# Two routed expert FFN passes around a decay-scan attention layer

A Trainium2 kernel in raw Bass, and a series of changes to it. Each change is traced through the code, then its result is given.

`X` stays in SBUF while each of two FFN passes walks four batches, each in 11 steps of three expert pairs with two 512-token chunks per pair. The sync queue loads the weight pairs and the routing weights, the scalar and Pool queues split each pair into `hi_w` and `lo_w`, the tensor queue forms three hi/lo products, and the vector queue gates and weights the hidden units. Normalisation and routing of the next batch run inside the current batch's steps through the banks `S0` and `S1`. Between the passes an attention loop projects k, v and r, scans over tokens, normalises over the whole batch and adds its result to `X`. Every cross-engine edge is a semaphore count, some with a starting credit, kept as use numbers such as `PASS_USES` and, on every queue but sync, by `Count` objects.

## The inputs

The reference program's inputs, by name, type and shape:

~~~text
L0_attn_x: float32 [4, 1024, 256]
L0_attn_Wr: float32 [256, 256]
L0_attn_Wk: float32 [256, 256]
L0_attn_Wv: float32 [256, 256]
L0_attn_Wo: float32 [256, 256]
L0_attn_decay: float32 [256]
L0_attn_gn_weight: float32 [256]
L0_attn_gn_bias: float32 [256]
L0_ffn_router_w: float32 [64, 256]
L0_ffn_gate_up_proj: float32 [64, 128, 256]
L0_ffn_down_proj: float32 [64, 256, 64]
L0_ffn_shared_gate_w: float32 [64, 256]
L0_ffn_shared_up_w: float32 [64, 256]
L0_ffn_shared_down_w: float32 [256, 64]
L0_ffn_shared_expert_gate_w: float32 [1, 256]
~~~

## The kernel

This version passes the check below.

~~~python
from contextlib import ExitStack, contextmanager
import concourse.bass as bass
from concourse import mybir
F32 = mybir.dt.float32
F32R = mybir.dt.float32r
ALU = mybir.AluOpType
ACT = mybir.ActivationFunctionType
AX_X = mybir.AxisListType.X
P = 128
D = 256
KC = D // P
B, T = 4, 1024
TILES = T // P
CH = 512
CHUNKS = T // CH
E, I, TOPK = 64, 64, 8
COLS = E + 1
PAIRS = E // 2 + 1
SLOTS = 3
STEPS = PAIRS // SLOTS
PAIR_W = 4 * P + D
SEAM = STEPS - 1
ROUTE = TILES
EPS = 1e-5
GOLD = 16
FIRST_PRODUCTS = ((0, 0), (0, 1), (1, 0))
assert PAIRS == STEPS * SLOTS and ROUTE < SEAM
SPLIT_CREDIT = SLOTS
DOWN_CREDIT = 4
WEIGHTED_CREDIT = 2 * SLOTS
HIDDEN_CREDIT = 1
PROJ_CREDIT = 2
class Count:
    def __init__(self, start=0):
        self.base, self.off = start, 0
    def at(self, more=0):
        return self.base + (self.off + more) if self.off + more else self.base
    def up(self):
        self.off += 1
        return self.at()
@contextmanager
def counted_loop(eng, times, counts, per):
    before = [(c.base, c.off) for c in counts]
    with eng.Fori(0, times) as i:
        for c, (base, off), k in zip(counts, before, per):
            c.base, c.off = base + i * k + off, 0
        yield i
        for c, k in zip(counts, per):
            assert c.off == k, (c.off, k)
    for c, (base, off), k in zip(counts, before, per):
        c.base, c.off = base, off + times * k
def build(nc, x, w_pairs, w_router, w_attn, decay, gn, eye, pos, out):
    with ExitStack() as ctx:
        def sb(name, shape, dt=F32):
            return ctx.enter_context(nc.sbuf_tensor(name, shape, dt))
        def bank(name):
            return ctx.enter_context(nc.psum_tensor(name, [P, CH], F32))
        def sem(name):
            return ctx.enter_context(nc.semaphore(name))
        X = sb("X", [P, B * TILES, D])
        raw_w = sb("raw_w", [P, SLOTS, PAIR_W])
        hi_w = sb("hi_w", [P, SLOTS, PAIR_W], F32R)
        lo_w = sb("lo_w", [P, SLOTS, PAIR_W], F32R)
        hi_z = sb("hi_z", [P, 2, KC, T], F32R)
        lo_z = sb("lo_z", [P, 2, KC, T], F32R)
        weight_b = sb("weight_b", [P, SLOTS, T])
        hid = sb("hid", [P, 2, CH])
        hi_h = sb("hi_h", [P, 2, CH], F32R)
        lo_h = sb("lo_h", [P, 2, CH], F32R)
        ffn_o = sb("ffn_o", [P, KC, T])
        z = sb("z", [P, D])
        zt = sb("zt", [P, KC, P])
        bn6 = sb("bn6", [P, 6])
        relay = sb("relay", [P, 1])
        mv = sb("mv", [P, 2])
        mean = sb("mean", [P, TILES])
        ve = sb("ve", [P, TILES])
        rstd = sb("rstd", [P, TILES])
        mhalf = sb("mhalf", [P, TILES])
        logit = sb("logit", [P, TILES, COLS])
        row_max = sb("row_max", [P, TILES])
        ex = sb("ex", [P, TILES, COLS])
        top = sb("top", [P, TILES, TOPK])
        rest = sb("rest", [P, TILES, E])
        tot = sb("tot", [P, TILES])
        rtot = sb("rtot", [P, TILES])
        comb = sb("comb", [P, TILES, COLS])
        comb_t = sb("comb_t", [COLS, T])
        ident = sb("ident", [P, P])
        router = sb("router", [P, KC, COLS])
        hi_a = sb("hi_a", [P, 4, KC, D], F32R)
        lo_a = sb("lo_a", [P, 4, KC, D], F32R)
        r_s = sb("r_s", [P, KC, T])
        k_s = hid
        state = sb("state", [P, KC, T])
        scale = sb("scale", [P, KC, T])
        inv = sb("inv", [P, KC, T])
        hi_n = sb("hi_n", [P, KC, T], F32R)
        lo_n = sb("lo_n", [P, KC, T], F32R)
        ones = sb("ones", [P, 1])
        mean_w = sb("mean_w", [P, P])
        par = sb("par", [P, 3, KC])
        bn24 = sb("bn24", [P, 4, 6])
        gstat = sb("gstat", [P, 8])
        aff = sb("aff", [P, 2, KC])
        O = [[bank(f"O{m}{c}") for c in range(CHUNKS)] for m in range(KC)]
        G, U, S0, S1 = bank("G"), bank("U"), bank("S0"), bank("S1")
        comb_d = nc.dram_tensor("comb_scratch", (2, COLS, T), F32).ap()
        raw_a = state[:, :, :].rearrange("p k t -> p (k t)")
        pos_b = r_s[:, 0, :]
        x_in = [sem(f"x_in{b}") for b in range(B)]
        consts_in = [sem(f"consts_in{i}") for i in range(7)]
        w_in = [sem(f"w_in{i}") for i in range(SLOTS)]
        weight_in = [sem(f"weight_in{i}") for i in range(SLOTS)]
        w_hi, w_split = sem("w_hi"), sem("w_split")
        gate_done, up_done, down_done = sem("gate_done"), sem("up_done"), sem("down_done")
        silu_done, gated, weighted, hid_hi, hidden = (sem(n) for n in ("silu_done", "gated", "weighted", "hid_hi", "hidden"))
        out0_done, out1_done = sem("out0_done"), sem("out1_done")
        s0_full, s0_used, s1_full, s1_used = (sem(n) for n in ("s0_full", "s0_used", "s1_full", "s1_used"))
        mean_done = sem("mean_done")
        var_done, rstd_done, z_done, z_hi = sem("var_done"), sem("rstd_done"), sem("z_done"), sem("z_hi")
        ex_in, ex_done, comb_done, comb_out = (sem(n) for n in ("ex_in", "ex_done", "comb_done", "comb_out"))
        dve_link, act_link = sem("dve_link"), sem("act_link")
        mem_set, exponent_set = sem("mem_set"), sem("exponent_set")
        k_full, v_full, r_full = sem("k_full"), sem("v_full"), sem("r_full")
        k_copied, k_scaled, kv_done, r_copied, r_scaled = (sem(n) for n in ("k_copied", "k_scaled", "kv_done", "r_copied", "r_scaled"))
        part_done, avg_done, group_var, group_rstd, spread_done, affine, normed, n_split, wo_done, added = (
            sem(n) for n in ("part_done", "avg_done", "group_var", "group_rstd", "spread_done", "affine", "normed", "n_split", "wo_done", "added"))
        a_hi, a_lo, table_done, table_in, decay_done = sem("a_hi"), sem("a_lo"), sem("table_done"), sem("table_in"), sem("decay_done")
        stored = sem("stored")
        PREP = TILES + 1
        PASS_USES = PREP + (B - 1) * (PREP + 2) + 2
        S0_AT = [0, PASS_USES + B * TILES]
        S1_AT = [0, PASS_USES]
        UNITS = 2 * SLOTS
        def walk_pass(eng, ps, prepare, block):
            prepare(ps)
            with eng.Fori(0, B - 1) as b:
                block(ps, b, False)
            block(ps, B - 1, True)
        blk = nc.Block()
        block_ctx = ctx.enter_context(blk)
        @block_ctx.sync
        def _(sp):
            sp.dma_start(X[:, 0:TILES, :], x[0].rearrange("(t p) c -> p t c", p=P)).then_inc(x_in[0], GOLD)
            sp.dma_start(ident[:], eye).then_inc(consts_in[0], GOLD)
            sp.dma_start(router[:], w_router).then_inc(consts_in[1], GOLD)
            for b in range(1, B):
                sp.dma_start(X[:, b * TILES:(b + 1) * TILES, :],
                             x[b].rearrange("(t p) c -> p t c", p=P)).then_inc(x_in[b], GOLD)
            def load_w(pair, n, p):
                sp.wait_ge(w_split, n + 1)
                sp.dma_start(raw_w[:, p, :], w_pairs[pair]).then_inc(w_in[p], GOLD)
            def step(ps, b, j, seam=False, final=False):
                s = (ps * B + b) * STEPS + j
                for p in range(SLOTS):
                    n = s * SLOTS + p
                    if not (seam and p > 0):
                        load_w(j * SLOTS + p + 2, n + 2, (p + 2) % SLOTS)
                    elif not final:
                        load_w(p - 1, n + 2, p - 1)
                    if p == 0 and isinstance(j, int) and j == 0:
                        sp.wait_ge(comb_out, GOLD * (ps * B + b + 1))
                    sp.wait_ge(weighted, 2 * n + 2)
                    par_b = (ps * B + b) % 2
                    for half in range(2):
                        e = E if (seam and p == SLOTS - 1) else (j * SLOTS + p) * 2 + half
                        sp.dma_start(weight_b[half * I:(half + 1) * I, p, :],
                                     comb_d[bass.ds(par_b, 1), bass.ds(e, 1), :].rearrange("o e t -> (o e) t").to_broadcast([I, T])).then_inc(weight_in[p], GOLD)
            def block(ps, b, last):
                step(ps, b, 0)
                with sp.Fori(1, SEAM) as j:
                    step(ps, b, j)
                step(ps, b, SEAM, True, last and ps == 1)
            load_w(0, 0, 0)
            load_w(1, 1, 1)
            sp.dma_start(raw_a, w_attn).then_inc(consts_in[2], GOLD)
            sp.dma_start(pos_b, pos.to_broadcast([P, T])).then_inc(consts_in[3], GOLD)
            sp.dma_start(par[:, 0, :], decay).then_inc(consts_in[4], GOLD)
            sp.dma_start(par[:, 1:3, :], gn).then_inc(consts_in[5], GOLD)
            for ps in range(2):
                walk_pass(sp, ps, lambda ps: None, block)
        @block_ctx.gpsimd
        def _(pool):
            pool.sem_inc(w_split, SPLIT_CREDIT)
            pool.sem_inc(down_done, DOWN_CREDIT)
            pool.sem_inc(weighted, WEIGHTED_CREDIT)
            pool.sem_inc(hidden, HIDDEN_CREDIT)
            pool.sem_inc(kv_done, PROJ_CREDIT)
            pool.memset(mhalf[:], -0.5).then_inc(exponent_set, 1)
            pool.wait_ge(exponent_set, 1)
            def rstd_of(j, n, tiles):
                tiles.off += n
                pool.wait_ge(var_done, tiles.at())
                pool.tensor_tensor(rstd[:, bass.ds(j, n)], ve[:, bass.ds(j, n)], mhalf[:, 0:n], ALU.pow).then_inc(rstd_done, 1)
            def split_lo(s, p):
                n = s * SLOTS + p
                pool.wait_ge(w_hi, n + 1)
                pool.tensor_tensor(lo_w[:, p, :], raw_w[:, p, :], hi_w[:, p, :].bitcast(F32),
                                   ALU.subtract).then_inc(w_split, 1)
            rst = Count()
            def split_ahead(s, p):
                split_lo(s + (p + 2) // SLOTS, (p + 2) % SLOTS)
            def prepare(ps):
                rstd_of(0, TILES, rst)
            def step(s, final=False):
                for p in range(SLOTS):
                    if not final or p + 2 < SLOTS:
                        split_ahead(s, p)
            def block(ps, b, last):
                s0 = (ps * B + b) * STEPS
                if not last:
                    with counted_loop(pool, TILES, [rst], [1]) as j:
                        rstd_of(j, 1, rst)
                        step(s0 + j)
                    for j in range(TILES, SEAM):
                        step(s0 + j)
                else:
                    with pool.Fori(0, SEAM) as j:
                        step(s0 + j)
                step(s0 + SEAM, final=last and ps == 1)
                if ps == 1:
                    pool.wait_ge(s0_used, uses_after(0, ps, b, last))
                    pool.wait_ge(s1_used, uses_after(1, ps, b, last))
                    pool.dma_start(out[bass.ds(b, 1), :, :].rearrange("o (t p) c -> p (o t) c", p=P),
                                   X[:, bass.ds(b * TILES, TILES), :]).then_inc(stored, GOLD)
            def uses_after(which, ps, b, last):
                at = (S0_AT if which == 0 else S1_AT)[ps] + PREP
                return at + (B - 1) * (PREP + 2) + 2 if last else at + (b + 1) * (PREP + 2)
            def pool_pass(ps):
                prepare(ps)
                with counted_loop(pool, B - 1, [rst], [TILES]) as b:
                    block(ps, b, False)
                block(ps, B - 1, True)
            split_lo(0, 0)
            split_lo(0, 1)
            pool_pass(0)
            with counted_loop(pool, B, [rst], [TILES]) as b:
                rstd_of(0, TILES, rst)
                for i in range(4):
                    c, m = divmod(i, KC)
                    q = b * 4 + i
                    pool.wait_ge(k_copied, q + 1)
                    if i == 0:
                        pool.wait_ge(table_done, 2 * KC)
                    pool.tensor_tensor(k_s[:, i % 2, :], k_s[:, i % 2, :], inv[:, m, c * CH:(c + 1) * CH],
                                       ALU.mult).then_inc(k_scaled, 1)
                    pool.wait_ge(r_copied, q + 1)
                    rs = r_s[:, m, c * CH:(c + 1) * CH]
                    pool.tensor_tensor(rs, rs, scale[:, m, c * CH:(c + 1) * CH], ALU.mult).then_inc(r_scaled, 1)
                pool.wait_ge(group_var, b + 1)
                pool.tensor_tensor(gstat[:, 6:7], gstat[:, 5:6], mhalf[:, 0:1], ALU.pow).then_inc(group_rstd, 1)
            pool_pass(1)
            pool.wait_ge(stored, B * GOLD)
        @block_ctx.scalar
        def _(act):
            zc = Count()
            ec = Count()
            def split_hi(s, p):
                n = s * SLOTS + p
                act.wait_ge(w_in[p], GOLD * (s + 1))
                act.wait_ge(down_done, 2 * n)
                nc.scalar.activation(hi_w[:, p, :], raw_w[:, p, :], ACT.Copy).then_inc(w_hi, 1)
            def silu(s, p, c):
                u = s * UNITS + 2 * p + c
                act.wait_ge(gate_done, u + 1)
                act.wait_ge(hidden, u)
                nc.scalar.activation(hid[:, c, :], G[:], ACT.Silu).then_inc(silu_done, 1)
            def high_z(zp, j, s0_at):
                act.wait_ge(s0_full, s0_at + 1)
                nc.scalar.activation(hi_z[:, zp, :, bass.ds(j * P, P)],
                                     S0[:, 0:D].rearrange("p (k t) -> p k t", k=KC), ACT.Copy).then_inc(z_hi, 1)
            def exps():
                k = ec.up()
                act.wait_ge(ex_in, k + k)
                nc.scalar.activation(ex[:], ex[:], ACT.Exp).then_inc(ex_done, 1)
            def store_comb(k, s0_at, s1_at):
                act.wait_ge(s0_used, s0_at + 1)
                act.wait_ge(s1_used, s1_at + 1)
                act.dma_start(comb_d[bass.ds(k % 2, 1)].rearrange("o e t -> (o e) t"), comb_t[:]).then_inc(comb_out, GOLD)
            def out_copy(k_block, c, s1_before):
                act.wait_ge(down_done, DOWN_CREDIT + 2 * PAIRS * (k_block + 1) - (1 - c))
                act.wait_ge(s1_full, s1_before)
                nc.scalar.activation(ffn_o[:, 0, c * CH:(c + 1) * CH], O[0][c][:], ACT.Copy, scale=0.5).then_inc(out0_done, 1)
            def step(s, final=False, side=None):
                for p in range(SLOTS):
                    silu(s, p, 0)
                    silu(s, p, 1)
                    if side and p == 1:
                        side()
                    if not final or p + 2 < SLOTS:
                        split_hi(s + (p + 2) // SLOTS, (p + 2) % SLOTS)
            def s1_before_seam(ps, b, last):
                at = S1_AT[ps] + PREP
                if last:
                    return at + (B - 1) * (PREP + 2)
                return at + b * (PREP + 2)
            def block(ps, b, last):
                k = ps * B + b
                s0 = k * STEPS
                if not last:
                    s0_at = S0_AT[ps] + PREP + b * (PREP + 2)
                    with act.Fori(0, TILES) as j:
                        step(s0 + j, side=lambda: high_z((b + 1) % 2, j, s0_at + j))
                    step(s0 + ROUTE, side=exps)
                    store_comb(k + 1, s0_at + TILES, S1_AT[ps] + PREP + b * (PREP + 2) + TILES)
                    for j in range(ROUTE + 1, SEAM):
                        step(s0 + j)
                else:
                    with act.Fori(0, SEAM) as j:
                        step(s0 + j)
                step(s0 + SEAM, final=last and ps == 1)
                for c in range(CHUNKS):
                    out_copy(k, c, s1_before_seam(ps, b, last))
            def prepare(ps):
                with act.Fori(0, TILES) as j:
                    high_z(0, j, S0_AT[ps] + j)
                exps()
                store_comb(0, S0_AT[ps] + TILES, S1_AT[ps] + TILES)
            def act_pass(ps):
                prepare(ps)
                with counted_loop(act, B - 1, [ec], [1]) as b:
                    block(ps, b, False)
                block(ps, B - 1, True)
            act.wait_ge(consts_in[4], GOLD)
            nc.scalar.activation(par[:, 0, :], par[:, 0, :], ACT.Sigmoid).then_inc(act_link, 1)
            act.wait_ge(decay_done, 1)
            nc.scalar.activation(par[:, 0, :], par[:, 0, :], ACT.Ln).then_inc(act_link, 1)
            act.wait_ge(act_link, 2)
            act.wait_ge(consts_in[3], GOLD)
            for m in range(KC):
                nc.scalar.activation(scale[:, m, :], pos_b, ACT.Exp, scale=par[:, 0, m:m + 1]).then_inc(table_in, 1)
            act.wait_ge(consts_in[2], GOLD)
            nc.scalar.activation(hi_a[:].rearrange("p w k n -> p (w k n)"), raw_a, ACT.Copy).then_inc(a_hi, 1)
            split_hi(0, 0)
            split_hi(0, 1)
            act_pass(0)
            with act.Fori(0, B) as b:
                with act.Fori(0, TILES) as j:
                    high_z(b % 2, j, PASS_USES + b * TILES + j)
                for i in range(4):
                    c, m = divmod(i, KC)
                    q = b * 4 + i
                    act.wait_ge(k_full, q + 1)
                    act.wait_ge(kv_done, q + 1)
                    nc.scalar.activation(k_s[:, i % 2, :], O[0][i % 2][:], ACT.Copy).then_inc(k_copied, 1)
                    act.wait_ge(r_full, q + 1)
                    if i == 0:
                        act.wait_ge(part_done, b * 1)
                    nc.scalar.activation(r_s[:, m, c * CH:(c + 1) * CH], (G if i % 2 == 0 else U)[:],
                                         ACT.Sigmoid).then_inc(r_copied, 1)
                act.wait_ge(affine, b + 1)
                for m in range(KC):
                    nc.scalar.activation(state[:, m, :], state[:, m, :], ACT.Identity, bias=aff[:, 1, m:m + 1],
                                         scale=aff[:, 0, m:m + 1]).then_inc(normed, 1)
            act_pass(1)
        @block_ctx.vector
        def _(dve):
            link = Count()
            vc = Count()
            zc = Count()
            rc = Count()
            def linked(ins):
                ins.then_inc(dve_link, 1)
                dve.wait_ge(dve_link, link.up())
            def stats(t, j):
                linked(nc.vector.bn_stats(bn6[:], X[:, bass.ds(t, 1), :].rearrange("p o c -> p (o c)")))
                nc.vector.tensor_copy(relay[:], bn6[:, 0:1])
                linked(nc.vector.bn_aggr(mv[:], bn6[:]))
                nc.vector.tensor_copy(mean[:, bass.ds(j, 1)], mv[:, 0:1]).then_inc(mean_done, 1)
                nc.vector.tensor_scalar(ve[:, bass.ds(j, 1)], mv[:, 1:2], EPS, None, ALU.add).then_inc(var_done, 1)
            def normalise(t, j, s0_at):
                dve.wait_ge(rstd_done, vc.at())
                dve.wait_ge(s0_full, s0_at)
                zc.up()
                nc.vector.tensor_scalar(z[:], X[:, bass.ds(t, 1), :].rearrange("p o c -> p (o c)"),
                                        mean[:, bass.ds(j, 1)],
                                        rstd[:, bass.ds(j, 1)], ALU.subtract, ALU.mult).then_inc(z_done, 1)
            def low_z(zp, j, s0_at, s1_at):
                dve.wait_ge(z_hi, zc.at())
                src = S0[:, 0:D].rearrange("p (k t) -> p k t", k=KC)
                ins = nc.vector.tensor_tensor(lo_z[:, zp, :, bass.ds(j * P, P)], src,
                                              hi_z[:, zp, :, bass.ds(j * P, P)].bitcast(F32), ALU.subtract)
                if s1_at is None:
                    ins.then_inc(s0_used, 1)
                    return
                dve.wait_ge(s1_full, s1_at)
                nc.vector.tensor_copy(zt[:], src).then_inc(s0_used, 1)
            def take_logits(j, s1_at):
                dve.wait_ge(s1_full, s1_at + 1)
                nc.vector.tensor_copy(logit[:, bass.ds(j, 1), :].rearrange("p o e -> p (o e)"),
                                      S1[:, 0:COLS]).then_inc(s1_used, 1)
            def route_in(s1_at):
                dve.wait_ge(s1_used, s1_at)
                linked(nc.vector.tensor_reduce(row_max[:], logit[:, :, 0:E], AX_X, ALU.max))
                nc.vector.tensor_tensor(ex[:, :, 0:E], logit[:, :, 0:E],
                                        row_max[:].rearrange("p (t o) -> p t o", o=1).to_broadcast([P, TILES, E]),
                                        ALU.subtract).then_inc(ex_in, 1)
                nc.vector.tensor_scalar(ex[:, :, E:COLS], logit[:, :, E:COLS], -1.0, None, ALU.mult).then_inc(ex_in, 1)
            def route_out():
                dve.wait_ge(ex_done, rc.up())
                linked(nc.vector.tensor_scalar(ex[:, :, E:COLS], ex[:, :, E:COLS], 1.0, None, ALU.add))
                nc.vector.reciprocal(comb[:, :, E:COLS], ex[:, :, E:COLS]).then_inc(dve_link, 1)
                link.up()
                for j in range(TILES):
                    nc.vector.max(top[:, j, :], ex[:, j, 0:E]).then_inc(dve_link, 1)
                    link.up()
                dve.wait_ge(dve_link, link.at())
                nc.vector.tensor_reduce(tot[:], top[:], AX_X, ALU.add).then_inc(dve_link, 1)
                link.up()
                for j in range(TILES):
                    nc.vector.match_replace(rest[:, j, :], top[:, j, :], ex[:, j, 0:E], 0.0).then_inc(dve_link, 1)
                    link.up()
                dve.wait_ge(dve_link, link.at())
                linked(nc.vector.reciprocal(rtot[:], tot[:]))
                linked(nc.vector.tensor_tensor(comb[:, :, 0:E], ex[:, :, 0:E], rest[:], ALU.subtract))
                nc.vector.tensor_tensor(comb[:, :, 0:E], comb[:, :, 0:E],
                                        rtot[:].rearrange("p (t o) -> p t o", o=1).to_broadcast([P, TILES, E]),
                                        ALU.mult).then_inc(comb_done, 1)
            def take_comb(s_at, s1_at, k_out):
                if k_out is not None:
                    dve.wait_ge(comb_out, GOLD * k_out)
                for h, (full, used, S, at) in enumerate(((s0_full, s0_used, S0, s_at), (s1_full, s1_used, S1, s1_at))):
                    dve.wait_ge(full, at + 1)
                    nc.vector.tensor_copy(comb_t[:, h * CH:(h + 1) * CH], S[0:COLS, :]).then_inc(used, 1)
            def unit(s, p, c):
                u = s * UNITS + 2 * p + c
                h = hid[:, c, :]
                dve.wait_ge(up_done, u + 1)
                dve.wait_ge(silu_done, u + 1)
                nc.vector.tensor_tensor(h, h, U[:], ALU.mult).then_inc(gated, 1)
                dve.wait_ge(gated, u + 1)
                if c == 0:
                    dve.wait_ge(weight_in[p], 2 * GOLD * (s + 1))
                nc.vector.tensor_tensor(h, h, weight_b[:, p, c * CH:(c + 1) * CH], ALU.mult).then_inc(weighted, 1)
                dve.wait_ge(weighted, u + 1 + WEIGHTED_CREDIT)
                dve.wait_ge(down_done, u + 3)
                nc.vector.tensor_copy(hi_h[:, c, :], h).then_inc(hid_hi, 1)
                dve.wait_ge(hid_hi, u + 1)
                nc.vector.tensor_tensor(lo_h[:, c, :], h, hi_h[:, c, :].bitcast(F32), ALU.subtract).then_inc(hidden, 1)
            def out_copy(k_block, c, s1_before):
                dve.wait_ge(down_done, DOWN_CREDIT + 2 * PAIRS * (k_block + 1) - (1 - c))
                dve.wait_ge(s1_full, s1_before)
                nc.vector.tensor_scalar(ffn_o[:, 1, c * CH:(c + 1) * CH], O[1][c][:], 0.5, None, ALU.mult).then_inc(out1_done, 1)
            def add_out(b, c, at0, at1):
                for g, (full, used, S, at) in enumerate(((s0_full, s0_used, S0, at0), (s1_full, s1_used, S1, at1))):
                    xt = X[:, bass.ds(b * TILES + c * 4 + g * 2, 2), :]
                    dve.wait_ge(full, at + 1)
                    nc.vector.tensor_tensor(xt, xt, S[:].rearrange("p (t c) -> p t c", t=2), ALU.add).then_inc(used, 1)
            def block(ps, b, last):
                k = ps * B + b
                s = k * STEPS
                at0 = S0_AT[ps] + PREP + b * (PREP + 2)
                at1 = S1_AT[ps] + PREP + b * (PREP + 2)
                if not last:
                    with counted_loop(dve, TILES, [link, vc, zc], [2, 1, 1]) as j:
                        t = (b + 1) * TILES + j
                        stats(t, j)
                        vc.up()
                        for p in range(SLOTS):
                            for c in range(CHUNKS):
                                unit(s + j, p, c)
                                if (p, c) == (0, 0):
                                    normalise(t, j, at0 + j)
                                if (p, c) == (1, 1):
                                    low_z((b + 1) % 2, j, at0 + j, at1 + j)
                        take_logits(j, at1 + j)
                    at0, at1 = at0 + TILES, at1 + TILES
                    route_in(at1)
                    for p in range(SLOTS):
                        for c in range(CHUNKS):
                            unit(s + ROUTE, p, c)
                        if p == 1:
                            route_out()
                    take_comb(at0, at1, k + 1)
                    at0, at1 = at0 + 1, at1 + 1
                    for j in range(ROUTE + 1, SEAM):
                        for p in range(SLOTS):
                            for c in range(CHUNKS):
                                unit(s + j, p, c)
                else:
                    with dve.Fori(0, SEAM) as j:
                        for p in range(SLOTS):
                            for c in range(CHUNKS):
                                unit(s + j, p, c)
                for p in range(SLOTS):
                    for c in range(CHUNKS):
                        unit(s + SEAM, p, c)
                s1_before = S1_AT[ps] + PREP + b * (PREP + 2)
                for c in range(CHUNKS):
                    out_copy(k, c, s1_before)
                for c in range(CHUNKS):
                    add_out(b, c, at0 + c, at1 + c)
                dve.wait_ge(s0_used, at0 + CHUNKS)
                dve.wait_ge(s1_used, at1 + CHUNKS)
            def prepare(ps):
                with counted_loop(dve, TILES, [link], [2]) as j:
                    stats(j, j)
                vc.up()
                at0, at1 = S0_AT[ps], S1_AT[ps]
                with counted_loop(dve, TILES, [zc], [1]) as j:
                    normalise(j, j, at0 + j)
                    low_z(0, j, at0 + j, at1 + j)
                    take_logits(j, at1 + j)
                route_in(at1 + TILES)
                route_out()
                take_comb(at0 + TILES, at1 + TILES, ps * B if ps else None)
            LINKS = 2 * TILES + 1 + 2 * TILES + 5
            def dve_pass(ps):
                if ps == 0:
                    dve.wait_ge(x_in[0], GOLD)
                prepare(ps)
                if ps == 0:
                    for b in range(1, B):
                        dve.wait_ge(x_in[b], GOLD)
                with counted_loop(dve, B - 1, [link, vc, zc, rc], [LINKS, TILES, TILES, 1]) as b:
                    block(ps, b, False)
                block(ps, B - 1, True)
            nc.vector.memset(ones[:], 1.0).then_inc(mem_set, 1)
            nc.vector.memset(mean_w[:], 1.0 / P).then_inc(mem_set, 1)
            dve.wait_ge(act_link, 1)
            nc.vector.tensor_scalar(par[:, 0, :], par[:, 0, :], 1e-7, None, ALU.max).then_inc(decay_done, 1)
            dve.wait_ge(table_in, KC)
            for m in range(KC):
                linked(nc.vector.tensor_scalar(inv[:, m, :], scale[:, m, :], 1e-10, None, ALU.max))
                nc.vector.reciprocal(inv[:, m, :], inv[:, m, :]).then_inc(table_done, 2)
            dve.wait_ge(a_hi, 1)
            nc.vector.tensor_tensor(lo_a[:].rearrange("p w k n -> p (w k n)"), raw_a,
                                    hi_a[:].rearrange("p w k n -> p (w k n)").bitcast(F32), ALU.subtract).then_inc(a_lo, 1)
            dve.wait_ge(consts_in[5], GOLD)
            dve_pass(0)
            dve.wait_ge(a_lo, 1)
            dve.wait_ge(mem_set, 2)
            A_LINKS = 2 * TILES + 4 + KC + 4 + 2 + 2 + KC
            with counted_loop(dve, B, [link, vc, zc], [A_LINKS, 1, TILES]) as b:
                with counted_loop(dve, TILES, [link], [2]) as j:
                    stats(b * TILES + j, j)
                vc.up()
                with counted_loop(dve, TILES, [zc], [1]) as j:
                    normalise(b * TILES + j, j, PASS_USES + b * TILES + j)
                    low_z(b % 2, j, PASS_USES + b * TILES + j, None)
                for i in range(4):
                    c, m = divmod(i, KC)
                    q = b * 4 + i
                    dst = state[:, m, c * CH:(c + 1) * CH]
                    dve.wait_ge(k_scaled, q + 1)
                    dve.wait_ge(v_full, q + 1)
                    nc.vector.tensor_tensor(dst, k_s[:, i % 2, :], O[1][i % 2][:], ALU.mult).then_inc(kv_done, 1)
                    dve.wait_ge(kv_done, q + 1 + PROJ_CREDIT)
                    start = 0.0 if c == 0 else state[:, m, c * CH - 1:c * CH]
                    linked(nc.vector.tensor_tensor_scan(dst, ones[:].to_broadcast([P, CH]), dst, start, ALU.mult, ALU.add))
                dve.wait_ge(r_scaled, b * 4 + 4)
                for m in range(KC):
                    linked(nc.vector.tensor_tensor(state[:, m, :], state[:, m, :], r_s[:, m, :], ALU.mult))
                for i in range(4):
                    c, m = divmod(i, KC)
                    linked(nc.vector.bn_stats(bn24[:, i, :], state[:, m, c * CH:(c + 1) * CH]))
                nc.vector.tensor_copy(relay[:], bn24[:, 0, 0:1])
                nc.vector.bn_aggr(gstat[:, 0:2], bn24[:].rearrange("p a s -> p (a s)")).then_inc(part_done, 1)
                dve.wait_ge(avg_done, 2 * b + 1)
                linked(nc.vector.tensor_copy(gstat[:, 2:3], S1[:, 0:1]))
                linked(nc.vector.tensor_tensor(gstat[:, 3:4], gstat[:, 0:1], gstat[:, 2:3], ALU.subtract))
                nc.vector.tensor_scalar(gstat[:, 4:5], gstat[:, 3:4], gstat[:, 3:4], gstat[:, 1:2],
                                        ALU.mult, ALU.add).then_inc(spread_done, 1)
                dve.wait_ge(avg_done, 2 * b + 2)
                nc.vector.tensor_scalar(gstat[:, 5:6], S1[:, 0:1], EPS, None, ALU.add).then_inc(group_var, 1)
                dve.wait_ge(group_rstd, b + 1)
                linked(nc.vector.tensor_scalar(aff[:, 0, :], par[:, 1, :], gstat[:, 6:7], None, ALU.mult))
                linked(nc.vector.tensor_scalar(gstat[:, 6:8], aff[:, 0, :], gstat[:, 2:3], None, ALU.mult))
                nc.vector.tensor_tensor(aff[:, 1, :], par[:, 2, :], gstat[:, 6:8], ALU.subtract).then_inc(affine, 1)
                for m in range(KC):
                    dve.wait_ge(normed, 2 * b + m + 1)
                    if m == 0:
                        dve.wait_ge(wo_done, 4 * b)
                    linked(nc.vector.tensor_copy(hi_n[:, m, :], state[:, m, :]))
                    nc.vector.tensor_tensor(lo_n[:, m, :], state[:, m, :], hi_n[:, m, :].bitcast(F32),
                                            ALU.subtract).then_inc(n_split, 1)
                for g in range(4):
                    dve.wait_ge(wo_done, 4 * b + g + 1)
                    xt = X[:, bass.ds(b * TILES + 2 * g, 2), :]
                    nc.vector.tensor_tensor(xt, xt, O[g // 2][g % 2][:].rearrange("p (t c) -> p t c", t=2),
                                            ALU.add).then_inc(added, 1)
                dve.wait_ge(added, 4 * b + 4)
            dve_pass(1)
        @block_ctx.tensor
        def _(pe):
            hl_w, hl_z, hl_h = (hi_w, lo_w), (hi_z, lo_z), (hi_h, lo_h)
            zc = Count()
            cc = Count()
            def project(dst, col, p, zp, c):
                n = 0
                for kc in range(KC):
                    for a, b_ in FIRST_PRODUCTS:
                        mm = nc.tensor.matmul(dst[:], hl_w[a][:, p, col + kc * P:col + (kc + 1) * P],
                                              hl_z[b_][:, zp, kc, c * CH:(c + 1) * CH], start=(n == 0), stop=(n == 5))
                        n += 1
                return mm
            def gate_up(s, p, c, zp):
                u = s * UNITS + 2 * p + c
                if c == 0:
                    pe.wait_ge(w_split, s * SLOTS + p + 1 + SPLIT_CREDIT)
                pe.wait_ge(silu_done, u)
                project(G, 0, p, zp, c).then_inc(gate_done, 1)
                pe.wait_ge(gated, u)
                project(U, KC * P, p, zp, c).then_inc(up_done, 1)
            def down(s, p, c, first=None, last=False):
                u = s * UNITS + 2 * p + c
                pe.wait_ge(hidden, u + 1 + HIDDEN_CREDIT)
                if first is not None:
                    pe.wait_ge(out0_done, first)
                    pe.wait_ge(out1_done, first)
                for m in range(KC):
                    for i, (a, b_) in enumerate(FIRST_PRODUCTS):
                        mm = nc.tensor.matmul(O[m][c][:], hl_w[a][:, p, 4 * P + m * P:4 * P + (m + 1) * P],
                                              hl_h[b_][:, c, :], start=(first is not None and i == 0),
                                              stop=(last and i == 2))
                mm.then_inc(down_done, 1)
            def transpose_z(s0_at):
                pe.wait_ge(z_done, zc.up())
                pe.wait_ge(s0_used, s0_at)
                for kc in range(KC):
                    mm = nc.tensor.transpose(S0[:, kc * P:(kc + 1) * P], z[:, kc * P:(kc + 1) * P], ident[:])
                mm.then_inc(s0_full, 1)
            def route_logits(s0_at, s1_at):
                pe.wait_ge(s0_used, s0_at + 1)
                pe.wait_ge(s1_used, s1_at)
                for kc in range(KC):
                    mm = nc.tensor.matmul(S1[:, 0:COLS], zt[:, kc, :], router[:, kc, :], start=(kc == 0), stop=(kc == 1))
                mm.then_inc(s1_full, 1)
            def transpose_comb(s0_at, s1_at):
                pe.wait_ge(comb_done, cc.up())
                for full, used, S, at, h in ((s0_full, s0_used, S0, s0_at, 0), (s1_full, s1_used, S1, s1_at, 1)):
                    pe.wait_ge(used, at)
                    for t in range(4):
                        mm = nc.tensor.transpose(S[0:COLS, t * P:(t + 1) * P], comb[:, h * 4 + t, :], ident[:])
                    mm.then_inc(full, 1)
            def transpose_out(k, c, s0_at, s1_at):
                pe.wait_ge(out0_done, 2 * k + c + 1)
                pe.wait_ge(out1_done, 2 * k + c + 1)
                for full, used, S, at, g in ((s0_full, s0_used, S0, s0_at, 0), (s1_full, s1_used, S1, s1_at, 1)):
                    pe.wait_ge(used, at)
                    for t in range(2):
                        tok = c * CH + (g * 2 + t) * P
                        for m in range(KC):
                            mm = nc.tensor.transpose(S[:, t * D + m * P:t * D + (m + 1) * P],
                                                     ffn_o[:, m, tok:tok + P], ident[:])
                    mm.then_inc(full, 1)
            def step(s, zp, first=None, seam=False, next_zp=None, side=None):
                for p in range(SLOTS):
                    at_seam = seam and p == SLOTS - 1
                    nxt = (s + (p + 1) // SLOTS, (p + 1) % SLOTS)
                    gate_up(s, p, 1, zp)
                    if side and p == 1:
                        side[0]()
                    fresh = first if p == 0 else None
                    down(s, p, 0, fresh, at_seam)
                    if side and p == 2 and len(side) > 1:
                        side[1]()
                    if not at_seam:
                        gate_up(*nxt, 0, zp)
                    elif next_zp is not None:
                        gate_up(*nxt, 0, next_zp)
                    down(s, p, 1, fresh, at_seam)
            def block(ps, b, last):
                k = ps * B + b
                s, zp = k * STEPS, k % 2
                at0 = S0_AT[ps] + PREP + b * (PREP + 2)
                at1 = S1_AT[ps] + PREP + b * (PREP + 2)
                if not last:
                    step(s, zp, first=2 * k, side=(lambda: transpose_z(at0), lambda: route_logits(at0, at1)))
                    with counted_loop(pe, TILES - 1, [zc], [1]) as i:
                        j = i + 1
                        step(s + j, zp, side=(lambda: transpose_z(at0 + j), lambda: route_logits(at0 + j, at1 + j)))
                    at0, at1 = at0 + TILES, at1 + TILES
                    step(s + ROUTE, zp)
                    transpose_comb(at0, at1)
                    at0, at1 = at0 + 1, at1 + 1
                    for j in range(ROUTE + 1, SEAM):
                        step(s + j, zp)
                else:
                    step(s, zp, first=2 * k)
                    with pe.Fori(1, SEAM) as j:
                        step(s + j, zp)
                step(s + SEAM, zp, seam=True, next_zp=None if last else (k + 1) % 2)
                for c in range(CHUNKS):
                    transpose_out(k, c, at0 + c, at1 + c)
            def pe_pass(ps):
                at0, at1 = S0_AT[ps], S1_AT[ps]
                with counted_loop(pe, TILES, [zc], [1]) as j:
                    transpose_z(at0 + j)
                    route_logits(at0 + j, at1 + j)
                transpose_comb(at0 + TILES, at1 + TILES)
                gate_up(ps * B * STEPS, 0, 0, 0)
                with counted_loop(pe, B - 1, [zc, cc], [TILES, 1]) as b:
                    block(ps, b, False)
                block(ps, B - 1, True)
            pe.wait_ge(consts_in[0], GOLD)
            pe.wait_ge(consts_in[1], GOLD)
            pe_pass(0)
            hl_a, hl_n = (hi_a, lo_a), (hi_n, lo_n)
            pe.wait_ge(a_lo, 1)
            pe.wait_ge(mem_set, 2)
            pe.wait_ge(out0_done, 2 * B)
            pe.wait_ge(out1_done, 2 * B)
            pe.wait_ge(silu_done, 2 * PAIRS * B)
            pe.wait_ge(gated, 2 * PAIRS * B)
            with counted_loop(pe, B, [zc], [TILES]) as b:
                with counted_loop(pe, TILES, [zc], [1]) as j:
                    transpose_z(PASS_USES + b * TILES + j)
                pe.wait_ge(s0_used, PASS_USES + (b + 1) * TILES)
                pe.wait_ge(added, 4 * b)
                for i in range(4):
                    c, m = divmod(i, KC)
                    q = b * 4 + i
                    for w, dst, full, guard in ((1, O[0][i % 2], k_full, k_copied), (2, O[1][i % 2], v_full, kv_done),
                                                (0, G if i % 2 == 0 else U, r_full, r_copied)):
                        if i >= 2:
                            pe.wait_ge(guard, q - 1 + (PROJ_CREDIT if guard is kv_done else 0))
                        n = 0
                        for kc in range(KC):
                            for a, b_ in FIRST_PRODUCTS:
                                mm = nc.tensor.matmul(dst[:], hl_a[a][:, w, kc, m * P:(m + 1) * P],
                                                      hl_z[b_][:, b % 2, kc, c * CH:(c + 1) * CH], start=(n == 0), stop=(n == 5))
                                n += 1
                        mm.then_inc(full, 1)
                pe.wait_ge(part_done, b + 1)
                nc.tensor.matmul(S1[:, 0:1], mean_w[:], gstat[:, 0:1], start=True, stop=True).then_inc(avg_done, 1)
                pe.wait_ge(spread_done, b + 1)
                nc.tensor.matmul(S1[:, 0:1], mean_w[:], gstat[:, 4:5], start=True, stop=True).then_inc(avg_done, 1)
                pe.wait_ge(n_split, 2 * b + 2)
                for g in range(4):
                    for t in range(2):
                        tok = (2 * g + t) * P
                        n = 0
                        for kc in range(KC):
                            for a, b_ in FIRST_PRODUCTS:
                                mm = nc.tensor.matmul(O[g // 2][g % 2][:, t * D:(t + 1) * D], hl_n[a][:, kc, tok:tok + P],
                                                      hl_a[b_][:, 3, kc, :], start=(n == 0), stop=(n == 5))
                                n += 1
                    mm.then_inc(wo_done, 1)
            pe_pass(1)
_INS = ["x", "w_pairs", "w_router", "w_attn", "decay", "gn", "eye", "pos"]
_OUT = ((4, 1024, 256), "float32")
def kernel(**inputs):
    import numpy as np
    import concourse.bacc as _bacc
    from concourse import mybir as _mybir
    from concourse.bass_utils import run_bass_kernel_spmd as _run
    a = {k: np.asarray(v) for k, v in inputs.items()}
    def f(name):
        return a["L0_ffn_" + name]
    gu = np.zeros((PAIRS * 2, 2, I, D), np.float32)
    gu[:E] = f("gate_up_proj").reshape(E, 2, I, D)
    gu[E, 0], gu[E, 1] = f("shared_gate_w"), f("shared_up_w")
    dn = np.zeros((PAIRS * 2, D, I), np.float32)
    dn[:E] = f("down_proj")
    dn[E] = f("shared_down_w")
    gu = gu.reshape(PAIRS, 2, 2, I, KC, P).transpose(0, 5, 2, 4, 1, 3).reshape(PAIRS, P, 4 * P)
    dn = dn.reshape(PAIRS, 2, D, I).transpose(0, 1, 3, 2).reshape(PAIRS, P, D)
    att = np.stack([a["L0_attn_" + n].T.reshape(KC, P, D) for n in ("Wr", "Wk", "Wv", "Wo")])
    arrays = {
        "x": a["L0_attn_x"],
        "w_pairs": np.concatenate([gu, dn], axis=2),
        "w_router": np.concatenate([f("router_w"), f("shared_expert_gate_w")]).T.reshape(KC, P, COLS).transpose(1, 0, 2),
        "w_attn": att.transpose(2, 0, 1, 3).reshape(P, 4 * KC * D),
        "decay": a["L0_attn_decay"].reshape(KC, P).T,
        "gn": np.stack([a["L0_attn_gn_weight"], a["L0_attn_gn_bias"]]).reshape(2, KC, P).transpose(2, 0, 1),
        "eye": np.eye(P, dtype=np.float32),
        "pos": np.arange(T, dtype=np.float32).reshape(1, T),
    }
    arrays = {f"in_{k}_dram": np.ascontiguousarray(arrays[k]) for k in _INS}
    nc = _bacc.Bacc("TRN2", target_bir_lowering=False, num_devices=1)
    args = [nc.dram_tensor(k, v.shape, _mybir.dt.from_np(v.dtype), kind="ExternalInput").ap() for k, v in arrays.items()]
    args.append(nc.dram_tensor("out_0_dram", _OUT[0], _mybir.dt.from_np(np.dtype(_OUT[1])), kind="ExternalOutput").ap())
    build(nc, *args)
    r = _run(nc, [arrays], core_ids=[0])
    return r.results[0]["out_0_dram"]
~~~

## The check

Each version is built for the chip and then run in the instruction-level simulator with its race detector on. The run must end, and the outputs must be finite and agree with the reference within bounds. A version can fail by a data race (a PSUM bank conflict among them), a semaphore race, a deadlock, NaN or inf, wrong values, a read of memory that it has not written, or a refusal by the build. The simulator fills memory that was never written with NaN and refuses most reads of bytes that still belong to an earlier tile.

## Change 1, to the kernel above

~~~diff
--- before.py
+++ after.py
@@ -121,7 +121,7 @@
         var_done, rstd_done, z_done, z_hi = sem("var_done"), sem("rstd_done"), sem("z_done"), sem("z_hi")
         ex_in, ex_done, comb_done, comb_out = (sem(n) for n in ("ex_in", "ex_done", "comb_done", "comb_out"))
         dve_link, act_link = sem("dve_link"), sem("act_link")
-        mem_set, exponent_set = sem("mem_set"), sem("exponent_set")
+        mem_set = sem("mem_set")
         k_full, v_full, r_full = sem("k_full"), sem("v_full"), sem("r_full")
         k_copied, k_scaled, kv_done, r_copied, r_scaled = (sem(n) for n in ("k_copied", "k_scaled", "kv_done", "r_copied", "r_scaled"))
         part_done, avg_done, group_var, group_rstd, spread_done, affine, normed, n_split, wo_done, added = (
@@ -187,8 +187,7 @@
             pool.sem_inc(weighted, WEIGHTED_CREDIT)
             pool.sem_inc(hidden, HIDDEN_CREDIT)
             pool.sem_inc(kv_done, PROJ_CREDIT)
-            pool.memset(mhalf[:], -0.5).then_inc(exponent_set, 1)
-            pool.wait_ge(exponent_set, 1)
+            pool.memset(mhalf[:], -0.5).then_inc(mem_set, 1)
             def rstd_of(j, n, tiles):
                 tiles.off += n
                 pool.wait_ge(var_done, tiles.at())
@@ -530,7 +529,7 @@
             dve.wait_ge(consts_in[5], GOLD)
             dve_pass(0)
             dve.wait_ge(a_lo, 1)
-            dve.wait_ge(mem_set, 2)
+            dve.wait_ge(mem_set, 3)
             A_LINKS = 2 * TILES + 4 + KC + 4 + 2 + 2 + KC
             with counted_loop(dve, B, [link, vc, zc], [A_LINKS, 1, TILES]) as b:
                 with counted_loop(dve, TILES, [link], [2]) as j:
@@ -699,7 +698,7 @@
             pe_pass(0)
             hl_a, hl_n = (hi_a, lo_a), (hi_n, lo_n)
             pe.wait_ge(a_lo, 1)
-            pe.wait_ge(mem_set, 2)
+            pe.wait_ge(mem_set, 3)
             pe.wait_ge(out0_done, 2 * B)
             pe.wait_ge(out1_done, 2 * B)
             pe.wait_ge(silu_done, 2 * PAIRS * B)
~~~

The change drops `exponent_set`, has Pool's memset of `mhalf` increment `mem_set` with no wait after it, and raises the `mem_set` waits on the vector and tensor queues to 3. Two things are to be checked: whether every `mem_set` wait is met only after all three memsets have landed, and whether the first `pow` in `rstd_of` is ordered after the memset that writes `mhalf`.

`mem_set` receives one increment from each of three memsets: `ones` and `mean_w` on the vector queue and `mhalf` on Pool. `dve.wait_ge(mem_set, 3)` and `pe.wait_ge(mem_set, 3)` need all three, so both are met only when every memset has completed. The first place holds.

The first `pow` comes from `rstd_of(0, TILES, rst)` on Pool and reads `mhalf[:, 0:n]`. Between the memset and it, Pool waits for `w_hi` at 1 and 2 inside two `split_lo` calls, and then for `var_done` at 8. `w_hi` is raised by the scalar queue's `split_hi`, and `var_done` by the vector queue's writes of `ve`. The memset's own increment goes to `mem_set`, whose two waits stand on other queues after their first pass.

Only queue position is left between write and read. The Trainium skill's GPSIMD page says completion gates what waits on the instruction's semaphore, not the next Pool instruction. Its measured stale read concerns another core's partitions, and here each core reads its own, so what breaks is the simulator's ordering rule: an unsynchronised read of `mhalf`.

Verdict: it fails with a data race.

Result: the version failed with a data race.

~~~text
RaceCondition: Single-core race (core 0)
READ(mhalf) without proper synchronization with prior op WRITE(mhalf) which is Pool instruction #5, but this READ is only synchronized with Pool instructions through #4.
Prior Instruction I-885 :  PL Memset out=[dt.float32@mhalf_set:[[8, 128], [1, 8]]] mode=Const constant=3204448256  update:S[mem_set]++1
Current Instruction I-891 :  PL TensorTensor wait:S[var_done]>=8 out=[dt.float32@rstd_set:[[8, 128], [1, 8]]] in=[dt.float32@ve_set:[[8, 128], [1, 8]], dt.float32@mhalf_set:[[8, 128], [1, 8]]] op=AluOpType.pow  update:S[rstd_done]++1
~~~

## Change 2, to the kernel above

~~~diff
--- before.py
+++ after.py
@@ -555,7 +555,6 @@
                 for i in range(4):
                     c, m = divmod(i, KC)
                     linked(nc.vector.bn_stats(bn24[:, i, :], state[:, m, c * CH:(c + 1) * CH]))
-                nc.vector.tensor_copy(relay[:], bn24[:, 0, 0:1])
                 nc.vector.bn_aggr(gstat[:, 0:2], bn24[:].rearrange("p a s -> p (a s)")).then_inc(part_done, 1)
                 dve.wait_ge(avg_done, 2 * b + 1)
                 linked(nc.vector.tensor_copy(gstat[:, 2:3], S1[:, 0:1]))
~~~

The change removes the `relay` copy that stood between the four `bn_stats` into `bn24` and the `bn_aggr` that reads them in the attention loop. Two things are to be checked: whether the `dve_link` waits alone order all four `bn_stats` writes before `bn_aggr` reads `bn24`, and whether `A_LINKS` still equals the `dve_link` increments made per batch.

Each of the four `bn_stats` is wrapped in `linked`, which attaches `ins.then_inc(dve_link, 1)` and then issues `dve.wait_ge(dve_link, link.up())`. `link` counts every `dve_link` increment, and all of them come from the vector queue, so each wait equals the total made so far. The wait after the fourth `bn_stats` is therefore met only when all four have completed. `bn_aggr` follows that wait directly, so its read of the 24 values in `bn24` sees finished writes. The skill's VectorE page names a semaphore among the things that make such a same-engine read safe.

The removed copy carried no `then_inc` and wrote `relay`, which no instruction takes as input. Increments per batch are 16 from eight `stats` calls, 4 from the scans, 2 from the products with `r_s`, 4 from `bn_stats`, 2 on `gstat`, 2 for `aff[:, 0, :]` and `gstat[:, 6:8]`, and 2 for `hi_n`. That is 32. `A_LINKS` is 16 + 4 + 2 + 4 + 2 + 2 + 2 = 32, so `assert c.off == k, (c.off, k)` holds and later waits keep their counts.

Verdict: it passes the check.

Result: the version passed the check.

## Change 3, to the kernel above

~~~diff
--- before.py
+++ after.py
@@ -28,7 +28,8 @@
 SPLIT_CREDIT = SLOTS
 DOWN_CREDIT = 4
 WEIGHTED_CREDIT = 2 * SLOTS
-HIDDEN_CREDIT = 1
+HIDDEN_CREDIT = 2
+ONE = 1
 PROJ_CREDIT = 2
 class Count:
     def __init__(self, start=0):
@@ -130,8 +131,9 @@
         stored = sem("stored")
         PREP = TILES + 1
         PASS_USES = PREP + (B - 1) * (PREP + 2) + 2
-        S0_AT = [0, PASS_USES + B * TILES]
-        S1_AT = [0, PASS_USES]
+        S0_AT = [ONE, ONE + PASS_USES + B * TILES]
+        S1_AT = [ONE, ONE + PASS_USES]
+        S0_ATT = ONE + PASS_USES
         UNITS = 2 * SLOTS
         def walk_pass(eng, ps, prepare, block):
             prepare(ps)
@@ -187,6 +189,8 @@
             pool.sem_inc(weighted, WEIGHTED_CREDIT)
             pool.sem_inc(hidden, HIDDEN_CREDIT)
             pool.sem_inc(kv_done, PROJ_CREDIT)
+            for guard in (s0_full, s0_used, s1_full, s1_used, out0_done, out1_done, part_done, added, wo_done):
+                pool.sem_inc(guard, ONE)
             pool.memset(mhalf[:], -0.5).then_inc(exponent_set, 1)
             pool.wait_ge(exponent_set, 1)
             def rstd_of(j, n, tiles):
@@ -346,7 +350,7 @@
                     nc.scalar.activation(k_s[:, i % 2, :], O[0][i % 2][:], ACT.Copy).then_inc(k_copied, 1)
                     act.wait_ge(r_full, q + 1)
                     if i == 0:
-                        act.wait_ge(part_done, b * 1)
+                        act.wait_ge(part_done, b + ONE)
                     nc.scalar.activation(r_s[:, m, c * CH:(c + 1) * CH], (G if i % 2 == 0 else U)[:],
                                          ACT.Sigmoid).then_inc(r_copied, 1)
                 act.wait_ge(affine, b + 1)
@@ -537,8 +541,8 @@
                     stats(b * TILES + j, j)
                 vc.up()
                 with counted_loop(dve, TILES, [zc], [1]) as j:
-                    normalise(b * TILES + j, j, PASS_USES + b * TILES + j)
-                    low_z(b % 2, j, PASS_USES + b * TILES + j, None)
+                    normalise(b * TILES + j, j, S0_ATT + b * TILES + j)
+                    low_z(b % 2, j, S0_ATT + b * TILES + j, None)
                 for i in range(4):
                     c, m = divmod(i, KC)
                     q = b * 4 + i
@@ -571,16 +575,16 @@
                 for m in range(KC):
                     dve.wait_ge(normed, 2 * b + m + 1)
                     if m == 0:
-                        dve.wait_ge(wo_done, 4 * b)
+                        dve.wait_ge(wo_done, 4 * b + ONE)
                     linked(nc.vector.tensor_copy(hi_n[:, m, :], state[:, m, :]))
                     nc.vector.tensor_tensor(lo_n[:, m, :], state[:, m, :], hi_n[:, m, :].bitcast(F32),
                                             ALU.subtract).then_inc(n_split, 1)
                 for g in range(4):
-                    dve.wait_ge(wo_done, 4 * b + g + 1)
+                    dve.wait_ge(wo_done, 4 * b + g + 1 + ONE)
                     xt = X[:, bass.ds(b * TILES + 2 * g, 2), :]
                     nc.vector.tensor_tensor(xt, xt, O[g // 2][g % 2][:].rearrange("p (t c) -> p t c", t=2),
                                             ALU.add).then_inc(added, 1)
-                dve.wait_ge(added, 4 * b + 4)
+                dve.wait_ge(added, 4 * b + 4 + ONE)
             dve_pass(1)
         @block_ctx.tensor
         def _(pe):
@@ -607,8 +611,8 @@
                 u = s * UNITS + 2 * p + c
                 pe.wait_ge(hidden, u + 1 + HIDDEN_CREDIT)
                 if first is not None:
-                    pe.wait_ge(out0_done, first)
-                    pe.wait_ge(out1_done, first)
+                    pe.wait_ge(out0_done, first + ONE)
+                    pe.wait_ge(out1_done, first + ONE)
                 for m in range(KC):
                     for i, (a, b_) in enumerate(FIRST_PRODUCTS):
                         mm = nc.tensor.matmul(O[m][c][:], hl_w[a][:, p, 4 * P + m * P:4 * P + (m + 1) * P],
@@ -635,8 +639,8 @@
                         mm = nc.tensor.transpose(S[0:COLS, t * P:(t + 1) * P], comb[:, h * 4 + t, :], ident[:])
                     mm.then_inc(full, 1)
             def transpose_out(k, c, s0_at, s1_at):
-                pe.wait_ge(out0_done, 2 * k + c + 1)
-                pe.wait_ge(out1_done, 2 * k + c + 1)
+                pe.wait_ge(out0_done, 2 * k + c + 1 + ONE)
+                pe.wait_ge(out1_done, 2 * k + c + 1 + ONE)
                 for full, used, S, at, g in ((s0_full, s0_used, S0, s0_at, 0), (s1_full, s1_used, S1, s1_at, 1)):
                     pe.wait_ge(used, at)
                     for t in range(2):
@@ -700,15 +704,15 @@
             hl_a, hl_n = (hi_a, lo_a), (hi_n, lo_n)
             pe.wait_ge(a_lo, 1)
             pe.wait_ge(mem_set, 2)
-            pe.wait_ge(out0_done, 2 * B)
-            pe.wait_ge(out1_done, 2 * B)
+            pe.wait_ge(out0_done, 2 * B + ONE)
+            pe.wait_ge(out1_done, 2 * B + ONE)
             pe.wait_ge(silu_done, 2 * PAIRS * B)
             pe.wait_ge(gated, 2 * PAIRS * B)
             with counted_loop(pe, B, [zc], [TILES]) as b:
                 with counted_loop(pe, TILES, [zc], [1]) as j:
-                    transpose_z(PASS_USES + b * TILES + j)
-                pe.wait_ge(s0_used, PASS_USES + (b + 1) * TILES)
-                pe.wait_ge(added, 4 * b)
+                    transpose_z(S0_ATT + b * TILES + j)
+                pe.wait_ge(s0_used, S0_ATT + (b + 1) * TILES)
+                pe.wait_ge(added, 4 * b + ONE)
                 for i in range(4):
                     c, m = divmod(i, KC)
                     q = b * 4 + i
@@ -723,7 +727,7 @@
                                                       hl_z[b_][:, b % 2, kc, c * CH:(c + 1) * CH], start=(n == 0), stop=(n == 5))
                                 n += 1
                         mm.then_inc(full, 1)
-                pe.wait_ge(part_done, b + 1)
+                pe.wait_ge(part_done, b + 1 + ONE)
                 nc.tensor.matmul(S1[:, 0:1], mean_w[:], gstat[:, 0:1], start=True, stop=True).then_inc(avg_done, 1)
                 pe.wait_ge(spread_done, b + 1)
                 nc.tensor.matmul(S1[:, 0:1], mean_w[:], gstat[:, 4:5], start=True, stop=True).then_inc(avg_done, 1)
~~~

The change raises `HIDDEN_CREDIT` to 2, gives nine more semaphores a starting credit of `ONE`, and shifts a set of waits and use counts to match. Two things are to be checked: whether the `hidden` wait in `silu` holds until the previous unit using that half of `hid` is finished, and whether the attention loop's `high_z` waits on `s0_full` for its own transpose into `S0`.

Unit u's `silu` writes the half of `hid` that unit u-2 used. With a credit of 2, `act.wait_ge(hidden, u)` covers only units up to u-3. Beside it stands `act.wait_ge(gate_done, u + 1)`. The tensor queue runs `down` of unit u-2 before `gate_up` of unit u, and that `down` waits in `hidden` for unit u-2's `lo_h` subtraction, the last read of that half. The first place holds through `gate_done`.

`PASS_USES` is 9 + 3·11 + 2 = 44. `s0_full` now starts at 1, so the first pass leaves it at 45, and attention's first transpose of `z` raises it to 46. For b = j = 0, `high_z(b % 2, j, PASS_USES + b * TILES + j)` waits for 44 + 1 = 45, which the last `transpose_out` already supplies.

The same 45 releases the vector queue's last `add_out` from `S0`: 1 + 9 + 33 + 1 + 1. The scalar Copy and the vector add then both read bank `S0` on all 128 partitions, unordered. The skill's PSUM page makes that a collision, reads included.

Verdict: it fails with a data race.

Result: the version failed with a data race.

~~~text
PsumBankConflict: PSUM bank conflict (core 0): Activation READ(S0) and the earlier DVE READ(S0) both use PSUM bank 6, partitions 0-31, and nothing orders them: the earlier instruction is DVE instruction #1483 and engine Activation is only synchronized with DVE instructions through #1481. Two engines may not access one 2048-byte PSUM bank within the same 32-partition quadrant at the same time, reads included and whether or not their bytes overlap (here partitions 0-127 on DVE and 0-127 on Activation): the bank is one single-ported RAM per partition and the hardware does not arbitrate. On trn2 the NEFF runs to completion and NRT reports TRAINIUM_NC_ERROR_TYPE_PSUM_COLLISION (NRT_EXEC_COMPLETED_WITH_ERR, code 1004), a colliding read can return corrupted data and a colliding Activation or DVE write is mostly dropped; measured for every pairing of a PE write, an Activation read or write and a DVE read or write in one block, clean across quadrants and across banks. Order the two with a semaphore wait, or put them on different banks. (neuron-cc's scheduler fences such pairs, in a pass concourse does not run; Tile serializes the accesses to each PSUM bank.)
[cut]
~~~

## Change 4, to the kernel above

~~~diff
--- before.py
+++ after.py
@@ -28,7 +28,8 @@
 SPLIT_CREDIT = SLOTS
 DOWN_CREDIT = 4
 WEIGHTED_CREDIT = 2 * SLOTS
-HIDDEN_CREDIT = 1
+HIDDEN_CREDIT = 2
+ONE = 1
 PROJ_CREDIT = 2
 class Count:
     def __init__(self, start=0):
@@ -130,8 +131,9 @@
         stored = sem("stored")
         PREP = TILES + 1
         PASS_USES = PREP + (B - 1) * (PREP + 2) + 2
-        S0_AT = [0, PASS_USES + B * TILES]
-        S1_AT = [0, PASS_USES]
+        S0_AT = [ONE, ONE + PASS_USES + B * TILES]
+        S1_AT = [ONE, ONE + PASS_USES]
+        S0_ATT = ONE + PASS_USES
         UNITS = 2 * SLOTS
         def walk_pass(eng, ps, prepare, block):
             prepare(ps)
@@ -187,6 +189,8 @@
             pool.sem_inc(weighted, WEIGHTED_CREDIT)
             pool.sem_inc(hidden, HIDDEN_CREDIT)
             pool.sem_inc(kv_done, PROJ_CREDIT)
+            for guard in (s0_full, s0_used, s1_full, s1_used, out0_done, out1_done, part_done, added, wo_done):
+                pool.sem_inc(guard, ONE)
             pool.memset(mhalf[:], -0.5).then_inc(exponent_set, 1)
             pool.wait_ge(exponent_set, 1)
             def rstd_of(j, n, tiles):
@@ -264,7 +268,7 @@
             def silu(s, p, c):
                 u = s * UNITS + 2 * p + c
                 act.wait_ge(gate_done, u + 1)
-                act.wait_ge(hidden, u)
+                act.wait_ge(hidden, u + HIDDEN_CREDIT - 1)
                 nc.scalar.activation(hid[:, c, :], G[:], ACT.Silu).then_inc(silu_done, 1)
             def high_z(zp, j, s0_at):
                 act.wait_ge(s0_full, s0_at + 1)
@@ -337,7 +341,7 @@
             act_pass(0)
             with act.Fori(0, B) as b:
                 with act.Fori(0, TILES) as j:
-                    high_z(b % 2, j, PASS_USES + b * TILES + j)
+                    high_z(b % 2, j, S0_ATT + b * TILES + j)
                 for i in range(4):
                     c, m = divmod(i, KC)
                     q = b * 4 + i
@@ -346,7 +350,7 @@
                     nc.scalar.activation(k_s[:, i % 2, :], O[0][i % 2][:], ACT.Copy).then_inc(k_copied, 1)
                     act.wait_ge(r_full, q + 1)
                     if i == 0:
-                        act.wait_ge(part_done, b * 1)
+                        act.wait_ge(part_done, b + ONE)
                     nc.scalar.activation(r_s[:, m, c * CH:(c + 1) * CH], (G if i % 2 == 0 else U)[:],
                                          ACT.Sigmoid).then_inc(r_copied, 1)
                 act.wait_ge(affine, b + 1)
@@ -537,8 +541,8 @@
                     stats(b * TILES + j, j)
                 vc.up()
                 with counted_loop(dve, TILES, [zc], [1]) as j:
-                    normalise(b * TILES + j, j, PASS_USES + b * TILES + j)
-                    low_z(b % 2, j, PASS_USES + b * TILES + j, None)
+                    normalise(b * TILES + j, j, S0_ATT + b * TILES + j)
+                    low_z(b % 2, j, S0_ATT + b * TILES + j, None)
                 for i in range(4):
                     c, m = divmod(i, KC)
                     q = b * 4 + i
@@ -571,16 +575,16 @@
                 for m in range(KC):
                     dve.wait_ge(normed, 2 * b + m + 1)
                     if m == 0:
-                        dve.wait_ge(wo_done, 4 * b)
+                        dve.wait_ge(wo_done, 4 * b + ONE)
                     linked(nc.vector.tensor_copy(hi_n[:, m, :], state[:, m, :]))
                     nc.vector.tensor_tensor(lo_n[:, m, :], state[:, m, :], hi_n[:, m, :].bitcast(F32),
                                             ALU.subtract).then_inc(n_split, 1)
                 for g in range(4):
-                    dve.wait_ge(wo_done, 4 * b + g + 1)
+                    dve.wait_ge(wo_done, 4 * b + g + 1 + ONE)
                     xt = X[:, bass.ds(b * TILES + 2 * g, 2), :]
                     nc.vector.tensor_tensor(xt, xt, O[g // 2][g % 2][:].rearrange("p (t c) -> p t c", t=2),
                                             ALU.add).then_inc(added, 1)
-                dve.wait_ge(added, 4 * b + 4)
+                dve.wait_ge(added, 4 * b + 4 + ONE)
             dve_pass(1)
         @block_ctx.tensor
         def _(pe):
@@ -607,8 +611,8 @@
                 u = s * UNITS + 2 * p + c
                 pe.wait_ge(hidden, u + 1 + HIDDEN_CREDIT)
                 if first is not None:
-                    pe.wait_ge(out0_done, first)
-                    pe.wait_ge(out1_done, first)
+                    pe.wait_ge(out0_done, first + ONE)
+                    pe.wait_ge(out1_done, first + ONE)
                 for m in range(KC):
                     for i, (a, b_) in enumerate(FIRST_PRODUCTS):
                         mm = nc.tensor.matmul(O[m][c][:], hl_w[a][:, p, 4 * P + m * P:4 * P + (m + 1) * P],
@@ -635,8 +639,8 @@
                         mm = nc.tensor.transpose(S[0:COLS, t * P:(t + 1) * P], comb[:, h * 4 + t, :], ident[:])
                     mm.then_inc(full, 1)
             def transpose_out(k, c, s0_at, s1_at):
-                pe.wait_ge(out0_done, 2 * k + c + 1)
-                pe.wait_ge(out1_done, 2 * k + c + 1)
+                pe.wait_ge(out0_done, 2 * k + c + 1 + ONE)
+                pe.wait_ge(out1_done, 2 * k + c + 1 + ONE)
                 for full, used, S, at, g in ((s0_full, s0_used, S0, s0_at, 0), (s1_full, s1_used, S1, s1_at, 1)):
                     pe.wait_ge(used, at)
                     for t in range(2):
~~~

The change raises `HIDDEN_CREDIT` to 2, starts nine more semaphores at `ONE`, and rewrites a set of waits and use counts to include these credits. Two things are to be checked: whether the tensor queue's `part_done` wait orders `bn_aggr`'s write of `gstat` before the mean matmul, and whether its attention-loop `s0_used` waits keep `transpose_z` from overwriting `S0` before `low_z` reads it.

`part_done` starts at 1, so `pe.wait_ge(part_done, b + 1)` at b = 0 is met by the credit alone. It does not order `bn_aggr`'s write of `gstat` before the mean matmul. That matmul stands behind the projections in the tensor queue, so an earlier fault is met first.

`transpose_z(PASS_USES + b * TILES + j)` asks for one `s0_used` count too few. It also waits for `z_done` of its own tile, raised by `normalise`, which stands behind the previous `low_z` in the vector queue, strict FIFO per the skill's PSUM page. `S0` is safe there.

The projections are gated by `pe.wait_ge(s0_used, PASS_USES + (b + 1) * TILES)`, which is 52 at b = 0. The count is 1 + 44 + 7 = 52 after seven `low_z` calls, so tile 7 of `lo_z` is not covered. At i = 0 and 1, c is 0 and only tiles 0 to 3 are read. At i = 2 the k projection reads columns 512 to 1023. Its guard, `k_copied` at 1, orders the scalar queue's `hi_z` writes, but the second product reads `lo_z` with tile 7 unsynchronised.

Verdict: it fails with a data race.

Result: the version failed with a data race.

~~~text
RaceCondition: Single-core race (core 0)
READ(lo_z) without proper synchronization with prior op WRITE(lo_z) which is DVE instruction #1540, but this READ is only synchronized with DVE instructions through #1539.
Prior Instruction I-3237 : DVE TensorTensor out=[dt.float32r@lo_z_set:R[DVE_tmp_3250][[4096, 128], [1024, 2], [1, 128]]] in=[dt.float32@S0_set:[[512, 128], [1, 256]], dt.float32@hi_z_set:R[DVE_tmp_3248][[4096, 128], [1024, 2], [1, 128]]] op=AluOpType.subtract  update:S[s0_used]++1
Current Instruction I-5896 :  PE Matmult out=[dt.float32@O00_set:[[512, 128], [1, 512]]] in=[dt.float32r@lo_z_set:R[PE_tmp_5894][[4096, 128], [1, 512]], dt.float32r@hi_a_set+512:[[2048, 128], [1, 128]]] start_tensor_calc=False stop_tensor_calc=False tile_size=(128, 128) tile_position=(0, 0) 
~~~
